# A change to a kernel

A Trainium2 kernel in raw Bass. Each change is traced through the code before it is run; then its result is given, and at the end why.

## The inputs

From the reference program:

~~~python
kernel_name = 'mk_gps_d1_gnn_r8_819f4f'
~~~

The reference program's inputs, by name, type and shape:

~~~text
x: float32 [6250, 256]
src: int32 [100000]
dst: int32 [100000]
L0_gnn_Wq: float32 [256, 256]
L0_gnn_Wk: float32 [256, 256]
L0_gnn_Wv: float32 [256, 256]
L0_gnn_Wo: float32 [256, 256]
L0_gnn_gamma: float32 [256]
L0_gnn_beta: float32 [256]
L0_mix_Wqkv: float32 [256, 768]
L0_mix_Wout: float32 [256, 256]
L0_mix_gamma: float32 [256]
L0_ffn_attention_mask: float32 [8, 1, 1, 512]
L0_ffn_wr: float32 [256, 1]
L0_ffn_br: float32 [1]
L0_ffn_w1: float32 [256, 1024]
L0_ffn_b1: float32 [1024]
L0_ffn_w2: float32 [1024, 256]
L0_ffn_b2: float32 [256]
~~~

## The kernel

This version passes the check below. Parts that the changes do not touch are left out, as marked.

~~~python
from contextlib import ExitStack
import numpy as np
import concourse.bass as bass
from concourse import mybir
F32 = mybir.dt.float32
BF16 = mybir.dt.bfloat16
I32 = mybir.dt.int32
ALU = mybir.AluOpType
ACT = mybir.ActivationFunctionType
AX = mybir.AxisListType.X
P = 128
N, D = 6250, 256
E = 100000
HEADS, DH = 8, 32
FF = 4 * D
NB = -(-N // P)
NLAST = N - (NB - 1) * P
TILES = -(-E // P)
ELAST = E - (TILES - 1) * P
GROUP = 16
QUADS = GROUP // 4
STEPS = -(-(TILES + NB - 1) // GROUP) * GROUP
TURNS = STEPS // GROUP
SROWS = -(-STEPS // P)
SALL = SROWS * P
SCALE = float(DH) ** -0.5
KEEP = max(1, N // 2) - 1
EPS = 1e-5
# ... lines 29 to 40 stand in the diff
    def now(self):
        v = self.base + self.n
        return v if self.turn is None else self.turn * self.per + v
    def inc(self, ins):
        ins.then_inc(self.sem, 1)
        self.n += 1
    def wait(self):
        self.eng.wait_ge(self.sem, self.now())
    def link(self, ins):
        self.inc(ins)
        self.wait()
# ... lines 52 to 59 left out
    def __init__(self, region, at=0):
        self.region, self.at = region, at
# ... lines 62 to 70 left out
        self.first = isinstance(i, int) and self.k < 1
# ... lines 72 to 80 left out
def ds(start, size):
    return bass.ds(start, size)
def need(eng, sem, value):
    if not isinstance(value, int) or value > 0:
        eng.wait_ge(sem, value)
def step_values(nc, m, engine, table, at, n, top):
    return nc.values_load_multi_w_load_instructions(
        m.TAB[table:table + 1, ds(at, n)], engines=bass.OrderedEngineSet([engine]), min_val=0, max_val=top,
        skip_runtime_bounds_check_because="made from a sum of NB - 1 comparisons")[1]
def setup_phase(nc, m, a):
    X = m.ring[:, 0:NB * D].rearrange("p (b c) -> p b c", b=NB)
    take = Carver(m.work)
    by_step = lambda v: v.rearrange("p (r e) -> p r e", r=SROWS)
# ... lines 94 to 100 stand in the diff
    PADI = take(P, I32)
    PASSED = take(SROWS * NB).rearrange("p (r b) -> p r b", r=SROWS)
    DROW, SROW, KEY, MASK, MASK2 = (by_step(take(SROWS * P)) for _ in range(5))
    DINT, SINT = (by_step(take(SROWS * P, I32)) for _ in range(2))
    RELB = by_step(take(SROWS * P // 2, BF16))
# ... lines 106 to 119 left out
    with ExitStack() as ctx:
        sem = lambda n: m.sem(n)
        PT = ctx.enter_context(nc.psum_tensor("PT", [P, 4, 512], F32))
        PC = ctx.enter_context(nc.psum_tensor("PC", [P, 512], F32))
        w_in, e_in, rows_in, end_set, end_in = (sem(n) for n in ("w_in", "e_in", "rows_in", "end_set", "end_in"))
        x_in = [sem(f"x_in{k}") for k in range(PARTS)]
        made, chain, counted, stat_var, stat_std = (sem(n) for n in (
# ... lines 127 to 135 left out
        def _(sp):
# ... lines 137 to 177 left out
        def _(pool):
# ... lines 179 to 210 left out
        def _(act):
# ... lines 212 to 221 left out
            mix = a.L0_mix_Wqkv.rearrange("(k p) n -> p k n", p=P)
# ... lines 223 to 242 left out
        def _(pe):
# ... lines 244 to 256 left out
        def _(dve):
# ... lines 258 to 263 left out
            dve.wait_ge(made, 3)
# ... lines 265 to 267 left out
            nc.vector.tensor_reduce(CUT, BELOW.rearrange("p r b -> p b r"), AX, ALU.add).then_inc(counted, 1)
            dve.wait_ge(counted, 2)
            t.link(nc.vector.tensor_tensor(CUT, PC[:, 0:NB], BLK, ALU.add))
            t.link(nc.vector.tensor_tensor(PASSED, last1(SID).broadcast_to(wide), block_row(CUT), ALU.is_ge))
            t.link(nc.vector.tensor_reduce(BF, PASSED[:, :, 1:NB], AX, ALU.add))
            t.link(nc.vector.tensor_tensor(TF, SID, BF, ALU.subtract))
# ... lines 274 to 287 stand in the diff
            t.link(nc.vector.tensor_scalar(HIGHI, PI, 4, None, ALU.arith_shift_right))
            t.inc(nc.vector.tensor_copy(LOW, LOWI))
# ... lines 290 to 298 left out
            nc.vector.tensor_copy(TABI[0:TABS * SROWS, :], PC[0:TABS * SROWS, P:2 * P]).then_inc(tab_made, 1)
# ... lines 300 to 303 left out
            t.wait()
# ... lines 305 to 349 left out
            t.link(nc.vector.reciprocal(m.rstd[:, :], m.rstd[:, :]))
def projection_phase(nc, m, a):
# ... lines 352 to 358 stand in the diff
    DIAG = take(D).rearrange("p (k c) -> p k c", k=2)
    with ExitStack() as ctx:
        sem = lambda n: m.sem(n)
        pair_sem = lambda n: [m.sem(f"{n}{u}") for u in range(2)]
        PX = ctx.enter_context(nc.psum_tensor("PX", [P, 2, 512], F32))
        PP = ctx.enter_context(nc.psum_tensor("PP", [P, 2, 6 * D], F32))
        xn_made, turned, xt_made, done = (sem(n) for n in ("p_xn", "p_turned", "p_xt", "p_done"))
# ... lines 366 to 372 stand in the diff
        def _(sp):
            def step(i, u):
                c = At(i, u)
                if c.real:
                    sp.wait_ge(xn_made, c.b + 1)
                    sp.dma_start(m.xn_d[ds(c.b * P, P), :], XN[:, c.u, :]).then_inc(xn_out[c.u], 16)
                    sp.wait_ge(xb_made, c.b + 1)
                    sp.dma_start(m.xb_d[ds(c.b * P, P), :], XB[:, c.u, :]).then_inc(xb_out[c.u], 16)
# ... lines 381 to 386 stand in the diff
                    sp.dma_start(m.mk_d[ds(c.b * P, P), :], MK[:, c.u, :]).then_inc(mix_out[c.u], 16)
                c = At(i, u, 3)
                if c.real:
                    sp.wait_ge(q_made, c.b + 1)
                    sp.dma_start(m.qs_d[ds(c.b * P, P), :], QM[:, c.u, :]).then_inc(qs_out[c.u], 16)
# ... lines 392 to 400 left out
        def _(pool):
            def step(i, u):
                c = At(i, u)
                if c.real:
                    if not c.first:
                        pool.wait_ge(xb_out[c.u], c.k * 16)
                    nc.gpsimd.tensor_tensor(XB[:, c.u, :], X[:, ds(c.b * D, D)], m.rows[:, 1, :], ALU.add).then_inc(xb_made, 1)
            staged(pool, step, 0)
        @block.scalar
        def _(act):
            def step(i, u):
                c = At(i, u)
                if c.real:
                    act.wait_ge(turned, c.b + 1)
                    need(act, done, c.b - 1)
                    nc.scalar.activation(XT[:, c.u, :, :], PX[:, c.u, 0:D].rearrange("p (k t) -> p k t", k=2),
                                         ACT.Copy).then_inc(xt_made, 1)
                c = At(i, u, 1)
                if c.real:
                    act.wait_ge(done, c.b + 1)
                    if not c.first:
                        act.wait_ge(mix_out[c.u], c.k * 32)
                    nc.scalar.activation(MV[:, c.u, :], PP[:, c.u, 4 * D:5 * D], ACT.Copy).then_inc(mv_copied, 1)
# ... lines 424 to 430 stand in the diff
                if c.real:
                    act.wait_ge(q_sub, c.b + 1)
                    nc.scalar.activation(QM[:, c.u, :], QM[:, c.u, :], ACT.Exp).then_inc(q_exp, 1)
            staged(act, step, 3)
        @block.tensor
        def _(pe):
            def step(i, u):
                c = At(i, u)
                if c.real:
                    pe.wait_ge(xn_made, c.b + 1)
                    for k in range(2):
                        ins = nc.tensor.transpose(PX[:, c.u, k * P:(k + 1) * P], XN[:, c.u, k * P:(k + 1) * P], m.ident[:, :])
                    ins.then_inc(turned, 1)
                c = At(i, u, 1)
                if c.real:
# ... lines 446 to 448 left out
                    for g in range(3):
                        for k in range(2):
                            ins = nc.tensor.matmul(PP[:, c.u, g * 512:(g + 1) * 512], XT[:, c.u, k, :],
# ... lines 452 to 455 left out
            for k in range(2):
                ins = nc.tensor.transpose(PX[:, 0, k * P:(k + 1) * P], TOP[:, k * P:(k + 1) * P], m.ident[:, :])
            ins.then_inc(top_turned, 1)
            pe.wait_ge(diag_made, 2)
            for k in range(2):
                ins = nc.tensor.matmul(PX[:, 1, k * P:(k + 1) * P], m.ones[:, :], DIAG[:, k, :], start=True, stop=True)
            ins.then_inc(spread, 1)
        @block.vector
        def _(dve):
# ... lines 465 to 467 left out
            def step(i, u):
                c = At(i, u)
                if c.real:
# ... lines 471 to 473 left out
                    nc.vector.tensor_scalar(XN[:, c.u, :], X[:, ds(c.b * D, D)], m.stat[:, ds(c.b, 1), 0], m.rstd[:, ds(c.b, 1)],
                                            ALU.subtract, ALU.mult).then_inc(xn_made, 1)
# ... lines 476 to 483 left out
                if c.real:
# ... lines 485 to 487 left out
                    t.link(nc.vector.tensor_reduce(QR[:, 0, :], q, AX, ALU.max))
                    if not c.first:
                        dve.wait_ge(qs_out[c.u], c.k * 16)
                    nc.vector.tensor_tensor(head(QM[:, c.u, :]), q, over(QR[:, 0, :]), ALU.subtract).then_inc(q_sub, 1)
                    dve.wait_ge(mk_copied, c.b + 1)
# ... lines 493 to 498 stand in the diff
            with dve.Fori(2, NB // 2) as i:
                t.enter(i - 2, 6)
# ... lines 501 to 511 left out
def edge_phase(nc, m, a):
    RING = m.ring.rearrange("p (s c) -> p s c", s=SLOTS)
    take = Carver(m.work)
    spare = Carver(m.WP.rearrange("p k n -> p (k n)"))
    OHT = take(2 * 8 * P).rearrange("p (h j e) -> p h j e", h=2, j=8)
    OH = take(2 * 8 * P).rearrange("p (h j n) -> p h j n", h=2, j=8)
    REL = take(8 * P, BF16).rearrange("p (h j e) -> p h j e", h=2, j=8)
# ... lines 519 to 525 stand in the diff
    RAW, YM, FACTOR = take(4), take(HEADS), take(HEADS)
    TOPS = take(8).rearrange("p (u k) -> p u k", u=2)
# ... lines 528 to 534 stand in the diff
    MIX = NB
# ... lines 536 to 546 stand in the diff
        kv_in = [sem(f"e_kv{k}") for k in range(2 * QUADS)]
        chunk_in = [sem(f"e_chunk{u}") for u in range(2)]
        q_out, mulled, scored, v_mulled, hot = (sem(n) for n in ("e_q", "e_mulled", "e_scored", "e_vmulled", "e_hot"))
        sc_turned, ends_made, ends_spread, subbed, exped, ex_turned = (sem(n) for n in (
            "e_scturned", "e_ends", "e_spread", "e_sub", "e_exp", "e_exturned"))
# ... lines 552 to 558 stand in the diff
        block = ctx.enter_context(nc.Block())
        def turns(eng, turn):
            for i in range(4):
                turn(i, i % 2)
            with eng.Fori(2, MIX // 2) as k:
                for u in range(2):
                    turn(k * 2 + u, u)
            for i in range(MIX // 2 * 2, TURNS + 2):
                turn(i, i % 2)
        def at_most(i, last):
# ... lines 569 to 574 stand in the diff
            return i * (per // 2) + (per - per // 2 * u)
        @block.sync
        def _(sp):
            def load_rel(i, h):
                sp.dma_start(REL[:, h, :, :], m.rel_rows[ds(i * GROUP + 8 * h, 8), :].rearrange("(o s) e -> o s e", o=1)
                             .broadcast_to([P, 8, P])).then_inc(rel_in[h], 16)
# ... lines 581 to 604 stand in the diff
            nc.gpsimd.memset(SAME, 0.0).then_inc(same, 1)
            for g in range(P // DH):
                pool.wait_ge(same, g + 1)
                nc.gpsimd.memset(SAME[g * DH:(g + 1) * DH, g * DH:(g + 1) * DH], 1.0).then_inc(same, 1)
            def turn(i, u):
                if at_most(i, TURNS - 1):
                    pool.wait_ge(idx_made[u], use(i, u, 2))
                    for q in range(QUADS):
                        if at_least(i, 2):
                            pool.wait_ge(v_mulled, i * 4 + (q - 7))
                        pool.sem_inc(passed, 1)
                        for j in range(4 * q, 4 * q + 4):
                            nc.gpsimd.indirect_dma_start(
# ... lines 618 to 627 stand in the diff
        def _(act):
            def index(i, u):
# ... lines 630 to 721 stand in the diff
                nc.tensor.matmul(PS_END, m.same_head[:, :], ENDS.rearrange("p e x -> p (e x)"),
                                 start=True, stop=True).then_inc(ends_spread, 1)
            def turn_weights(c, u):
                pe.wait_ge(exped, c + 1)
                nc.tensor.transpose(PS_EX, EXI[:, 0:P], m.ident[:, :]).then_inc(ex_turned, 1)
            def turn_factor(c, u):
# ... lines 728 to 769 stand in the diff
                ins = nc.tensor.transpose(PQ[:, 0, k * P:(k + 1) * P], CTX[:, k, :], m.ident[:, :])
            ins.then_inc(ctx_turned, 1)
            pe.wait_ge(ctxt_made, 1)
            for k in range(2):
                ins = nc.tensor.matmul(PQ[:, 1, k * D:(k + 1) * D], CTXT[:, k, :], m.Wout[:, k, :], start=True, stop=True)
            ins.then_inc(m_made, 1)
        @block.vector
        def _(dve):
            def hots_t(i, h):
                dve.wait_ge(rel_in[h], i * 16 + 16)
                need(dve, q_out, i * 4 + (2 * h - 2))
                nc.vector.tensor_scalar(OHT[:, h, :, :], REL[:, h, :, :], m.iota_col[:, 0:1], None,
                                        ALU.is_equal).then_inc(hot_t[h], 1)
            def hots(c, h):
                need(dve, stepped, c * GROUP + (8 * h - 8))
                nc.vector.tensor_tensor(OH[:, h, :, :], m.iota_row[:, :].rearrange("p (o n) -> p o n", o=1).broadcast_to([P, 8, P]),
                                        m.REL[:, ds(c * GROUP + 8 * h, 8)].rearrange("p (j o) -> p j o", o=1).broadcast_to([P, 8, P]),
                                        ALU.is_equal).then_inc(hot, 1)
            def multiply(i, u, q):
# ... lines 789 to 791 left out
                nc.vector.tensor_tensor(PR[:, q % 2, :, :], PQ[:, q % 2, :].rearrange("p (j c) -> p j c", j=4),
                                        quad(u, q)[:, :, 0:D], ALU.mult).then_inc(mulled, 1)
            def add_up(i, u, q):
                dve.wait_ge(mulled, i * 4 + (q + 1))
                if q == 0:
                    need(dve, sc_turned, i - 1)
                nc.vector.tensor_reduce(SC[:, u, :].rearrange("p (h j) -> p j h", h=HEADS)[:, 4 * q:4 * q + 4, :],
                                        PR[:, q % 2, :, :].rearrange("p j (h d) -> p j h d", d=DH), AX, ALU.add).then_inc(scored, 1)
# ... lines 800 to 808 stand in the diff
                cut = CT[:, u, CUT0:CUT0 + P + 1]
                t.link(nc.vector.tensor_tensor_scan(TOP, cut[:, 0:P], PS_SC, -BIG, ALU.add, ALU.max))
                t.link(nc.vector.tensor_tensor_scan(TOP[:, ::-1], cut[:, 1:P + 1][:, ::-1], TOP[:, ::-1], -BIG, ALU.add, ALU.max))
                nc.vector.tensor_tensor(ENDS, m.diag[:, :].rearrange("p (o x) -> p o x", o=1).broadcast_to([P, 2, GROUP]),
                                        TOP[:, 0:P:P - 1].rearrange("p (e o) -> p e o", o=1).broadcast_to([P, 2, GROUP]),
                                        ALU.mult).then_inc(ends_made, 1)
            def whole_top(t, c, u):
# ... lines 816 to 829 left out
                t.inc(nc.vector.tensor_tensor(EXI[:, 0:P], PS_SC, TOP, ALU.subtract))
                t.wait()
                dve.sem_inc(subbed, 1)
            def keep_alpha(c):
                dve.wait_ge(exped, c + 1)
# ... lines 835 to 845 stand in the diff
            def turn(i, u):
# ... lines 847 to 865 stand in the diff
                if soft:
                    whole_top(t, c, v)
# ... lines 868 to 889 stand in the diff
            for i in range(4):
                turn(i, i % 2)
            with dve.Fori(2, MIX // 2) as k:
                t.enter(k - 2, 18)
                for u in range(2):
                    turn(k * 2 + u, u)
# ... lines 896 to 903 stand in the diff
            dve.wait_ge(same, P // DH + 1)
            for k in range(2):
                nc.vector.scalar_tensor_tensor(out=CTX[:, k, :], in0=SUM[:, k, 0:P], scalar=RDEN[:, k:k + 1], in1=SAME,
# ... lines 907 to 911 left out
def output_phase(nc, m, a):
    X2 = m.ring[:, 0:NB * D]
    take = Carver(m.work)
    pair = lambda n: take(2 * n).rearrange("p (u c) -> p u c", u=2)
    NI, QI, XB, AI, YG, ZG, BASE = (pair(D) for _ in range(7))
    ATQ = pair(2 * D)
# ... lines 918 to 920 left out
    WM, MEAN = take(2 * D).rearrange("p (k c) -> p k c", k=2), take(2)
    with ExitStack() as ctx:
        sem = lambda n: m.sem(n)
        pair_sem = lambda n: [m.sem(f"{n}{u}") for u in range(2)]
        PT = ctx.enter_context(nc.psum_tensor("POT", [P, 2, 512], F32))
        PO = ctx.enter_context(nc.psum_tensor("POO", [P, 2, 512], F32))
# ... lines 927 to 936 left out
        def _(sp):
# ... lines 938 to 970 left out
        def _(act):
# ... lines 972 to 1006 left out
        def _(pe):
            def step(i, u):
                c = At(i, u)
                if c.real:
# ... lines 1011 to 1015 left out
                    for k in range(2):
                        ins = nc.tensor.transpose(PT[:, c.u, k * P:(k + 1) * P], AI[:, c.u, k * P:(k + 1) * P], m.ident[:, :])
# ... lines 1018 to 1026 left out
                    for k in range(2):
                        ins = nc.tensor.matmul(PO[:, c.u, D:2 * D], ATQ[:, c.u, D + k * P:D + (k + 1) * P], WM[:, k, :],
# ... lines 1029 to 1032 left out
        def _(dve):
# ... lines 1034 to 1095 left out
def feed_forward_phase(nc, m, a):
    KT = -(-KEEP // P)
# ... lines 1098 to 1101 left out
    take, spot = Carver(m.ring), Carver(m.work)
    HOT = take(NB * P).rearrange("p (b q) -> p b q", b=NB)
    LIST = take(NB * 2 * KT).rearrange("p (b k t) -> p b k t", b=NB, k=2)
    XG, BG, TMP, RES = (take(4 * D).rearrange("p (b c) -> p b c", b=4) for _ in range(4))
    W1 = spot(2 * FF).rearrange("p (k n) -> p k n", k=2)
    W2 = spot(2 * FF).rearrange("p (c n) -> p c n", c=8)
    HT = m.work[:, 4096:4096 + 8 * 512].rearrange("p (c t) -> p c t", c=8)
    XT = m.work[:, 4096 + 4096:4096 + 4096 + 1024].rearrange("p (k t) -> p k t", k=2)
    S = [m.work[:, 4096 + 5120 + 64 * k:4096 + 5120 + 64 * k + NB] for k in range(9)]
# ... lines 1111 to 1118 left out
    with ExitStack() as ctx:
        sem = lambda n: m.sem(n)
        PH = ctx.enter_context(nc.psum_tensor("PFH", [P, 4, 512], F32))
        PY = ctx.enter_context(nc.psum_tensor("PFY", [P, 2, 512], F32))
        PX = ctx.enter_context(nc.psum_tensor("PFX", [P, 2, 512], F32))
        PS, PL = PX[:, 0, :], PX[:, 1, :]
# ... lines 1125 to 1157 left out
            def scatter(i, b, n):
                if b == 0:
                    pool.wait_ge(iz, i + 1)
                pool.wait_ge(done, i * 4 + b + 1)
                pool.sem_inc(passed, 1)
                nc.gpsimd.indirect_dma_start(
                    out=a.out[:, :], out_offset=bass.IndirectOffsetOnAxis(ap=IS[0:n, b:b + 1], axis=0),
                    in_=RES[0:n, b, :], in_offset=None).then_inc(out_done[b], 16)
# ... lines 1166 to 1204 left out
        def _(pe):
# ... lines 1206 to 1221 left out
            def turn(i, n):
                for b in range(n):
                    pe.wait_ge(x_in[b], (i + 1) * 16)
                    for k in range(2):
                        ins = nc.tensor.transpose(PX[:, k, b * P:(b + 1) * P], XG[:, b, k * P:(k + 1) * P], m.ident[:, :])
                ins.then_inc(x_turned, 1)
            def hidden(i, n, first):
                pe.wait_ge(x_copied, i * 2 + 2)
                for c in range(8):
                    if c >= 4 or not first:
                        pe.wait_ge(h_act, i * 8 + c - 3)
                    for k in range(2):
                        ins = nc.tensor.matmul(PH[:, c % 4, 0:n], W1[:, k, c * P:(c + 1) * P], XT[:, k, 0:n],
                                               start=(k == 0), stop=(k == 1))
                    ins.then_inc(h_made, 1)
            def out(i, n, first):
                pe.wait_ge(h_act, i * 8 + 8)
                for b in range(n):
                    if b >= 2 or not first:
                        pe.wait_ge(y_taken, i * 4 + b - 1)
                    for c in range(8):
                        ins = nc.tensor.matmul(PY[:, b % 2, 0:D], HT[:, c, b * P:(b + 1) * P], W2[:, c, :],
# ... lines 1244 to 1261 left out
        def _(dve):
# ... lines 1263 to 1378 left out
def build_program(nc, a):
    m = Mem()
# ... lines 1381 to 1387 stand in the diff
        m.rows = sb("row_vectors", [P, 5, D])
        m.REL, m.SRC = sb("relative", [P, STEPS]), sb("source", [P, STEPS])
        m.IDX = sb("index", [P, SLOTS], I32)
        m.TAB = sb("step_tables", [TABS, SALL], I32)
# ... lines 1392 to 1396 left out
        m.weight = sb("weight", [P, NB])
        m.TOPB = sb("mix_k_top", [P, D])
        dram = lambda n, shape, dt=F32: nc.dram_tensor(n, shape, dt, kind="Internal").ap()
        m.dst_rows, m.src_rows = dram("dst_rows", [TILES, P], I32), dram("src_rows", [TILES, P], I32)
# ... lines 1401 to 1407 stand in the diff
            used = []
            m.sem = lambda name: used.append(nc.alloc_semaphore(name)) or used[-1]
# ... lines 1410 to 1428 left out
~~~

## The check

Each version is built for the chip and then run in the instruction-level simulator with its race detector on. The run must end, and the outputs must be finite and agree with the reference within bounds. A version can fail by a data race, a semaphore race, a deadlock, NaN or inf, wrong values, a read of memory that it has not written, or a refusal by the build. The simulator fills memory that was never written with NaN and refuses most reads of bytes that still belong to an earlier tile.

## Change 1, to the kernel above

~~~diff
--- before.py
+++ after.py
@@ -29,12 +29,15 @@
 BIG = 1e30
 HW = DH + 1
 AW = HEADS * HW
+KVW = D + AW
 SLOTS = 2 * GROUP
 BANK = 512
 MARK = 300
 CUT0, EQ0, EQC0, XA0, CW = 0, P + 1, P + 129, P + 136, 2 * P + 136
-TAB_Q, TAB_OPEN, TAB_NEXT, TAB_SHUT, TAB_SLOT = range(5)
-TABS = 5
+TAB_Q, TAB_OPEN, TAB_SHUT = range(3)
+TABS = 3
+A_EXP, A_COPY = 2, 6
+P_END, P_EX, P_F, P_CTX = (0, 2), (1, 2), (2, 0), (3, 2)
 class Tally:
     def __init__(self, eng, sem):
         self.eng, self.sem, self.base, self.n, self.turn, self.per = eng, sem, 0, 0, None, 0
@@ -94,7 +97,8 @@
     ENDI, ENDF = take(SROWS, I32), take(SROWS)
     BELOW = take(SROWS * NB).rearrange("p (r b) -> p r b", r=SROWS)
     CUT, BLK, START = take(NB), take(NB), take(NB)
-    SID, BF, TF, OFF, HALF = (take(SROWS) for _ in range(5))
+    SID, BF, TF, OFF = (take(SROWS) for _ in range(4))
+    THIRD = [take(SROWS) for _ in range(3)]
     TI = take(SROWS, I32)
     TABF = take(TABS * SROWS).rearrange("p (k r) -> p k r", k=TABS)
     TABI = take(P, I32)
@@ -274,14 +278,18 @@
             t.link(nc.vector.tensor_scalar(OFF, TF, float(TILES - 1), 4.0 * NB * P, ALU.is_gt, ALU.mult))
             t.link(nc.vector.tensor_scalar(TF, TF, float(TILES - 1), None, ALU.min))
             nc.vector.tensor_copy(TI, TF).then_inc(tiles_known, 1)
-            t.inc(nc.vector.tensor_reduce(HALF, PASSED[:, :, 2:NB:2], AX, ALU.add))
+            for k in range(3):
+                t.inc(nc.vector.tensor_reduce(THIRD[k], PASSED[:, :, 3 - k:NB:3], AX, ALU.add))
             t.link(nc.vector.scalar_tensor_tensor(out=OFF, in0=BF, scalar=float(-P), in1=OFF, op0=ALU.mult, op1=ALU.add))
-            t.link(nc.vector.scalar_tensor_tensor(out=HALF, in0=HALF, scalar=-2.0, in1=BF, op0=ALU.mult, op1=ALU.add))
+            for k in range(3):
+                t.link(nc.vector.scalar_tensor_tensor(out=THIRD[k], in0=THIRD[k], scalar=-3.0, in1=BF, op0=ALU.mult, op1=ALU.add))
             t.inc(nc.vector.tensor_scalar(TABF[:, TAB_Q, :], BF, 1.0, float(AW), ALU.add, ALU.mult))
-            t.inc(nc.vector.tensor_scalar(TABF[:, TAB_OPEN, :], HALF, float(BANK), None, ALU.mult))
-            t.inc(nc.vector.tensor_scalar(TABF[:, TAB_NEXT, :], HALF, float(-BANK), float(BANK + MARK), ALU.mult, ALU.add))
-            t.inc(nc.vector.tensor_scalar(TABF[:, TAB_SHUT, :], HALF, float(-BANK), float(BANK), ALU.mult, ALU.add))
-            t.link(nc.vector.tensor_scalar(TABF[:, TAB_SLOT, :], BF, float(AW), None, ALU.mult))
+            t.inc(nc.vector.tensor_scalar(THIRD[1], THIRD[1], 1.0, 4.0, ALU.add, ALU.mult))
+            t.inc(nc.vector.tensor_scalar(THIRD[2], THIRD[2], 2.0, None, ALU.add))
+            t.wait()
+            t.inc(nc.vector.tensor_tensor(TABF[:, TAB_OPEN, :], THIRD[0], THIRD[1], ALU.add))
+            t.link(nc.vector.scalar_tensor_tensor(out=TABF[:, TAB_SHUT, :], in0=BF, scalar=4.0 * AW, in1=THIRD[2],
+                                                  op0=ALU.mult, op1=ALU.add))
             dve.sem_inc(tab_known, 1)
             dve.wait_ge(made, 12)
             t.inc(nc.vector.tensor_scalar(LOWI, PI, GROUP - 1, None, ALU.bitwise_and))
@@ -352,7 +360,7 @@
     X = m.ring[:, 0:NB * D]
     take = Carver(m.work)
     pair = lambda n: take(2 * n).rearrange("p (u c) -> p u c", u=2)
-    XN, MK, MV, QM, XB, KV = (pair(n) for n in (D, D, D, D, D, 2 * D))
+    XN, MK, MV, QM, XB, KV = (pair(n) for n in (D, D, D, D, D, KVW))
     XT = pair(D).rearrange("p u (k t) -> p u k t", k=2)
     QR = take(2 * HEADS).rearrange("p (s h) -> p s h", s=2)
     TOP, TOPT = take(D), take(2)
@@ -366,7 +374,7 @@
         mv_copied, kv_copied, mk_copied, maxed = (sem(n) for n in ("p_mv", "p_kv", "p_mk", "p_max"))
         q_sub, q_exp, q_made = (sem(n) for n in ("p_qsub", "p_qexp", "p_qmade"))
         xn_out, xb_out, kv_out, mix_out, qs_out = (pair_sem(n) for n in ("p_xno", "p_xbo", "p_kvo", "p_mixo", "p_qso"))
-        xb_made = sem("p_xb")
+        xb_made, ones_set = sem("p_xb"), sem("p_ones")
         chain, top_turned, diag_made, spread = (m.sem(n) for n in ("p_chain", "p_topt", "p_diag", "p_spread"))
         block = ctx.enter_context(nc.Block())
         @block.sync
@@ -381,6 +389,8 @@
                 c = At(i, u, 1)
                 if c.real:
                     sp.wait_ge(kv_copied, c.b + 1)
+                    if c.first:
+                        sp.wait_ge(ones_set, 1)
                     sp.dma_start(m.kv_d[ds(c.b * P, P), :], KV[:, c.u, :]).then_inc(kv_out[c.u], 16)
                     sp.wait_ge(mk_copied, c.b + 1)
                     sp.dma_start(m.mv_d[ds(c.b * P, P), :], MV[:, c.u, :]).then_inc(mix_out[c.u], 16)
@@ -424,7 +434,9 @@
                     nc.scalar.activation(m.QA[:, ds(c.b * AW + AW, D)], PP[:, c.u, 0:D], ACT.Copy)
                     if not c.first:
                         act.wait_ge(kv_out[c.u], c.k * 16)
-                    nc.scalar.activation(KV[:, c.u, :], PP[:, c.u, D:3 * D], ACT.Copy).then_inc(kv_copied, 1)
+                    nc.scalar.activation(KV[:, c.u, 0:D], PP[:, c.u, D:2 * D], ACT.Copy)
+                    nc.scalar.activation(KV[:, c.u, D:KVW].rearrange("p (h w) -> p h w", w=HW)[:, :, 0:DH],
+                                         PP[:, c.u, 2 * D:3 * D].rearrange("p (h d) -> p h d", d=DH), ACT.Copy).then_inc(kv_copied, 1)
                     need(act, maxed, c.b - 1)
                     nc.scalar.activation(MK[:, c.u, :], PP[:, c.u, 3 * D:4 * D], ACT.Copy).then_inc(mk_copied, 1)
                 c = At(i, u, 2)
@@ -493,6 +505,7 @@
                     need(dve, maxed, c.b)
                     n = NLAST if isinstance(c.b, int) and c.b == NB - 1 else P
                     nc.vector.tensor_tensor(TOP[0:n, :], TOP[0:n, :], MK[0:n, c.u, :], ALU.max).then_inc(maxed, 1)
+            nc.vector.memset(KV[:, :, D:KVW].rearrange("p u (h w) -> p u h w", w=HW)[:, :, :, DH], 1.0).then_inc(ones_set, 1)
             t.link(nc.vector.memset(TOP, -BIG))
             for s in range(4):
                 step(s // 2, s % 2)
@@ -519,7 +532,7 @@
     PR = take(2 * 4 * D).rearrange("p (v j c) -> p v j c", v=2, j=4)
     WV = take(GROUP * AW).rearrange("p (j w) -> p j w", j=GROUP)
     SC = take(2 * P).rearrange("p (u r) -> p u r", u=2)
-    TOP = take(P)
+    TOP, EXT = take(P), take(P)
     EXI = take(P + 1)
     ENDS = take(2 * GROUP).rearrange("p (e x) -> p e x", e=2)
     SPREAD = take(4 * 2 * GROUP).rearrange("p (k x) -> p k x", k=4)
@@ -528,7 +541,7 @@
     ZERO = take(AW // 2, BF16)
     SAME, RDEN = take(P), take(2)
     CT = spare(2 * CW).rearrange("p (u w) -> p u w", u=2)
-    MK, KX = spare(D), spare(D)
+    MK, KX = spare(D), spare(2 * D).rearrange("p (u c) -> p u c", u=2)
     MV = spare(2 * P + 2).rearrange("p (k w) -> p k w", k=2)
     SUM = spare(2 * P + 2).rearrange("p (k w) -> p k w", k=2)
     CTX, CTXT = (spare(2 * P).rearrange("p (k c) -> p k c", k=2) for _ in range(2))
@@ -536,11 +549,10 @@
     with ExitStack() as ctx:
         sem = lambda n: m.sem(n)
         PQ = ctx.enter_context(nc.psum_tensor("PQ", [P, 2, 2 * BANK], F32))
-        PA = ctx.enter_context(nc.psum_tensor("PACC", [P, 2 * BANK], F32))
+        PA = ctx.enter_context(nc.psum_tensor("PACC", [P, 3 * BANK], F32))
         PS = ctx.enter_context(nc.psum_tensor("PSM", [P, BANK], F32))
-        PC = ctx.enter_context(nc.psum_tensor("PCX", [P, BANK], F32))
-        PS_SC, PS_END = PS[:, 0:P], PS[:, P:P + 2 * GROUP]
-        PS_EX, PS_F = PS[:, 160:160 + P], PS[:, 288:288 + HEADS]
+        PS_SC, PS_END, PS_F = PS[:, 0:P], PS[:, P:P + 2 * GROUP], PS[:, 160:160 + HEADS]
+        PS_EX, PS_CTX = PS_SC, PS[:, 168:168 + 2 * P + 2]
         rel_in = [sem(f"e_rel{h}") for h in range(2)]
         hot_t = [sem(f"e_hott{h}") for h in range(2)]
         idx_made = [sem(f"e_idx{u}") for u in range(2)]
@@ -552,7 +564,7 @@
         y_made, f_made, ex_copied, f_copied, rescaled = (sem(n) for n in (
             "e_y", "e_f", "e_excopied", "e_fcopied", "e_rescaled"))
         stepped, shut, zeroed, chain = (sem(n) for n in ("e_stepped", "e_shut", "e_zeroed", "e_chain"))
-        mk_in, mv_in, k_sub, k_exp, ctx_out = (sem(n) for n in ("e_mk", "e_mv", "e_ksub", "e_kexp", "e_ctx"))
+        mk_in, mv_in, k_sub, k_exp, ctx_out, summed = (sem(n) for n in ("e_mk", "e_mv", "e_ksub", "e_kexp", "e_ctx", "e_summed"))
         same, chain_c, ctx_made, ctx_turned, ctxt_made, m_made = (sem(n) for n in (
             "e_same", "e_chainc", "e_cm", "e_ct", "e_ctt", "e_m"))
         passed = sem("e_passed")
@@ -569,6 +581,8 @@
             return not isinstance(i, int) or i <= last
         def at_least(i, first):
             return not isinstance(i, int) or i >= first
+        def bank(v):
+            return nc.s_assert_within(v * BANK, 0, 2 * BANK, skip_runtime_bounds_check_because="made modulo 3")
         def quad(u, q):
             return RING[:, u * GROUP + 4 * q:u * GROUP + 4 * q + 4, :]
         def use(i, u, per):
@@ -581,24 +595,31 @@
             def load_chunk(i, u):
                 sp.dma_start(CT[:, u, :], m.chunk_d[ds(i * GROUP, GROUP), :].rearrange("(o j) w -> o j w", o=1)
                              .broadcast_to([HEADS, GROUP, CW])).then_inc(chunk_in[u], 16)
-            def load_mix(i):
+            def load_key(i):
                 sp.dma_start(MK, m.mk_d[ds(i * P, P), :]).then_inc(mk_in, 16)
+            def load_value(i):
                 sp.dma_start(MV[:, :, 0:P], m.mv_d[ds(i * P, P), :].rearrange("p (k c) -> p k c", k=2)).then_inc(mv_in, 16)
             def turn(i, u):
-                for h in range(2):
-                    if at_most(i, TURNS - 2):
-                        sp.wait_ge(hot_t[h], i + 1)
-                        load_rel(i + 1, h)
+                if at_most(i, TURNS - 2):
+                    sp.wait_ge(hot_t[0], i + 1)
+                    load_rel(i + 1, 0)
                 if at_least(i, 1) and at_most(i, TURNS - 2):
-                    need(sp, f_copied, i)
+                    sp.wait_ge(f_made, i)
                     load_chunk(i + 1, 1 - u)
+                if at_least(i, 1) and at_most(i, MIX - 1):
+                    sp.wait_ge(ctx_out, i)
+                    load_value(i)
+                if at_most(i, TURNS - 2):
+                    sp.wait_ge(hot_t[1], i + 1)
+                    load_rel(i + 1, 1)
                 if at_most(i, MIX - 2):
-                    sp.wait_ge(ctx_out, i + 1)
-                    load_mix(i + 1)
+                    sp.wait_ge(k_sub, i + 1)
+                    load_key(i + 1)
             for h in range(2):
                 load_rel(0, h)
                 load_chunk(h, h)
-            load_mix(0)
+            load_key(0)
+            load_value(0)
             turns(sp, turn)
         @block.gpsimd
         def _(pool):
@@ -618,10 +639,6 @@
                                 out=RING[:, u * GROUP + j, :], out_offset=None, in_=m.kv_d[:, :],
                                 in_offset=bass.IndirectOffsetOnAxis(ap=m.IDX[:, u * GROUP + j:u * GROUP + j + 1], axis=0)
                             ).then_inc(kv_in[u * QUADS + q], 16)
-                if at_most(i, MIX - 1):
-                    pool.wait_ge(mk_in, i * 16 + 16)
-                    need(pool, ctx_out, i)
-                    nc.gpsimd.tensor_tensor(KX, MK, m.TOPB[:, :], ALU.subtract).then_inc(k_sub, 1)
             pool.wait_ge(same, P // DH + 1)
             turns(pool, turn)
         @block.scalar
@@ -630,92 +647,94 @@
                 need(act, mulled, i * 4 - 4)
                 nc.scalar.activation(m.IDX[:, u * GROUP:(u + 1) * GROUP], m.SRC[:, ds(i * GROUP, GROUP)],
                                      ACT.Copy).then_inc(idx_made[u], 2)
-            def close(c, q, banks, slots):
-                for j in range(4):
-                    s = c * GROUP + (4 * q + j)
-                    need(act, stepped, s)
-                    nc.scalar.activation(m.QA[:, ds(slots[4 * (q % 2) + j], AW)], PA[:, ds(banks[4 * (q % 2) + j], AW)],
-                                         ACT.Copy).then_inc(shut, 1)
-            def tables(c, h):
-                return [step_values(nc, m, mybir.EngineType.Activation, table, c * GROUP + 8 * h, 8, top)
-                        for table, top in ((TAB_SHUT, BANK), (TAB_SLOT, (NB - 1) * AW))]
+            def ends_of(c, h):
+                return step_values(nc, m, mybir.EngineType.Activation, TAB_SHUT, c * GROUP + 8 * h, 8, NB * AW * 4)
+            def close(c, s, w):
+                need(act, stepped, c * GROUP + s)
+                nc.scalar.activation(m.QA[:, ds(w // 4, AW)], PA[:, ds(bank(w % 4), AW)], ACT.Copy).then_inc(shut, 1)
             def turn(i, u):
+                late, soft = at_least(i, 2), at_least(i, 1) and at_most(i, TURNS)
+                c = i - 1
+                w = ends_of(i - 2, 1) if late else None
                 if at_most(i, TURNS - 2):
                     index(i + 1, 1 - u)
-                if at_least(i, 2):
-                    banks, slots = tables(i - 2, 1)
-                    close(i - 2, 2, banks, slots)
-                    close(i - 2, 3, banks, slots)
-                if at_least(i, 1) and at_most(i, TURNS):
-                    c = i - 1
+                if late:
+                    for s in range(A_EXP):
+                        close(i - 2, 8 + s, w[s])
+                if soft:
                     act.wait_ge(subbed, c + 1)
                     nc.scalar.activation(EXI, EXI, ACT.Exp, scale=SCALE).then_inc(exped, 1)
+                if at_least(i, 1) and at_most(i, MIX):
+                    act.wait_ge(k_sub, i)
+                    nc.scalar.activation(KX[:, 1 - u, :], KX[:, 1 - u, :], ACT.Exp).then_inc(k_exp, 1)
+                if late:
+                    for s in range(A_EXP, A_COPY):
+                        close(i - 2, 8 + s, w[s])
+                if soft:
                     act.wait_ge(ex_turned, c + 1)
-                    need(act, stepped, c * GROUP)
-                    nc.scalar.activation(WV.rearrange("p j (h w) -> p h j w", w=HW)[:, :, :, DH],
-                                         PS_EX.rearrange("p (h j) -> p h j", h=HEADS), ACT.Copy).then_inc(ex_copied, 1)
+                    need(act, v_mulled, c * 4)
+                    nc.scalar.activation(EXT, PS_EX, ACT.Copy).then_inc(ex_copied, 1)
+                if late:
+                    for s in range(A_COPY, 8):
+                        close(i - 2, 8 + s, w[s])
+                w = ends_of(c, 0) if soft else None
+                if soft:
                     act.wait_ge(f_made, c + 1)
                     need(act, rescaled, c)
                     nc.scalar.activation(FACTOR, PS_F, ACT.Copy).then_inc(f_copied, 1)
-                    banks, slots = tables(c, 0)
-                    close(c, 0, banks, slots)
-                if at_most(i, MIX - 1):
-                    act.wait_ge(k_sub, i + 1)
-                    nc.scalar.activation(KX, KX, ACT.Exp).then_inc(k_exp, 1)
-                if at_least(i, 1) and at_most(i, TURNS):
-                    close(i - 1, 1, banks, slots)
+                    for s in range(4):
+                        close(c, s, w[s])
+                if soft:
+                    for s in range(4, 8):
+                        close(c, s, w[s])
             index(0, 0)
             turns(act, turn)
             act.wait_ge(stepped, STEPS)
-            nc.scalar.activation(m.QA[:, NB * AW:(NB + 1) * AW], PA[:, (NB - 1) % 2 * BANK:(NB - 1) % 2 * BANK + AW],
+            nc.scalar.activation(m.QA[:, NB * AW:(NB + 1) * AW], PA[:, (NB - 1) % 3 * BANK:(NB - 1) % 3 * BANK + AW],
                                  ACT.Copy).then_inc(shut, 1)
         @block.tensor
         def _(pe):
-            def expand(i, q, j, block_of):
+            def expand(i, q, j, start):
+                if j == 0:
+                    if q % 2 == 0:
+                        pe.wait_ge(hot_t[q // 2], i + 1)
+                    need(pe, mulled, i * 4 + (q - 1))
                 ins = nc.tensor.matmul(PQ[:, q % 2, j * D:(j + 1) * D], OHT[:, q // 2, 4 * (q % 2) + j, :],
-                                       m.QA[:, ds(block_of[4 * (q % 2) + j], D)], start=True, stop=True)
+                                       m.QA[:, ds(start, D)], start=True, stop=True)
                 if j == 3:
                     ins.then_inc(q_out, 1)
-            def begin_expand(i, q):
-                if q % 2 == 0:
-                    pe.wait_ge(hot_t[q // 2], i + 1)
-                need(pe, mulled, i * 4 + (q - 1))
-            def scatter(c, q, j, open_bank):
+            def scatter(c, q, j, v):
                 if j == 0:
                     pe.wait_ge(v_mulled, c * 4 + (q + 1))
                     if q % 2 == 0:
                         pe.wait_ge(hot, c * 2 + (q // 2 + 1))
                     if q == 0:
                         pe.wait_ge(rescaled, c + 1)
-                nc.tensor.matmul(PA[:, ds(open_bank[4 * (q % 2) + j], AW)], OH[:, q // 2, 4 * (q % 2) + j, :],
+                nc.tensor.matmul(PA[:, ds(bank(v % 4), AW)], OH[:, q // 2, 4 * (q % 2) + j, :],
                                  WV[:, 4 * q + j, :], start=False, stop=False, skip_group_check=True)
-            def mark(c, q, j, next_bank):
-                pe.wait_ge(shut, c * GROUP + (4 * q + j + 1))
-                nc.tensor.matmul(PA[:, ds(next_bank[4 * (q % 2) + j], 1)], ZERO[0:1, 0:P], ZERO[0:1, 0:1],
+            def mark(c, q, j, v):
+                need(pe, shut, c * GROUP + (4 * q + j))
+                nc.tensor.matmul(PA[:, ds(bank(v // 4) + MARK, 1)], ZERO[0:1, 0:P], ZERO[0:1, 0:1],
                                  start=True, stop=True, skip_group_check=True).then_inc(stepped, 1)
-            def values(table, s, h, top):
-                return step_values(nc, m, mybir.EngineType.PE, table, s * GROUP + 8 * h, 8, top)
-            def slot(grow, block_of, sums, open_bank, next_bank, then=None, later=None):
+            def rows_of(i, h):
+                return step_values(nc, m, mybir.EngineType.PE, TAB_Q, i * GROUP + 8 * h, 8, NB * AW)
+            def banks_of(c, h):
+                return step_values(nc, m, mybir.EngineType.PE, TAB_OPEN, c * GROUP + 8 * h, 8, 10)
+            def slot(grow, sums, at, to, extra):
                 if grow:
-                    begin_expand(*grow)
-                    expand(*grow, 0, block_of)
-                if then:
-                    then()
-                if later:
-                    if grow:
-                        expand(*grow, 1, block_of)
-                    later()
+                    expand(*grow, 0, at[0])
                 for j in range(4):
+                    if j in extra:
+                        extra[j]()
                     if sums:
-                        scatter(*sums, j, open_bank)
-                    k = j + 2 if later else j + 1
-                    if grow and k < 4:
-                        expand(*grow, k, block_of)
+                        scatter(*sums, j, to[j])
+                    if grow and j < 3:
+                        expand(*grow, j + 1, at[j + 1])
                     if sums:
-                        mark(*sums, j, next_bank)
+                        mark(*sums, j, to[j])
             def turn_scores(c, u):
                 pe.wait_ge(scored, c * 4 + 4)
-                need(pe, f_copied, c)
+                need(pe, summed, min(c, MIX) if isinstance(c, int) else c)
                 nc.tensor.transpose(PS_SC, SC[:, u, :], m.ident[:, :]).then_inc(sc_turned, 1)
             def spread_ends(c):
                 pe.wait_ge(ends_made, c + 1)
@@ -728,42 +747,48 @@
                 pe.wait_ge(y_made, c + 1)
                 pe.wait_ge(ex_copied, c + 1)
                 nc.tensor.matmul(PS_F, CT[:, u, XA0:XA0 + P], YM, start=True, stop=True).then_inc(f_made, 1)
-            def context(i):
+            def context(i, u):
                 n = NLAST if isinstance(i, int) and i == MIX - 1 else P
                 pe.wait_ge(k_exp, i + 1)
                 pe.wait_ge(mv_in, i * 16 + 16)
+                pe.wait_ge(f_copied, i + 1)
                 for k in range(2):
-                    ins = nc.tensor.matmul(PC[:, k * (P + 1):(k + 1) * (P + 1)], KX[0:n, k * P:(k + 1) * P], MV[0:n, k, :],
-                                           start=(isinstance(i, int) and i == 0 and k == 0), stop=False, skip_group_check=True)
+                    ins = nc.tensor.matmul(PS_CTX[:, k * (P + 1):(k + 1) * (P + 1)], KX[0:n, u, k * P:(k + 1) * P], MV[0:n, k, :],
+                                           start=True, stop=True)
                 ins.then_inc(ctx_out, 1)
             def turn(i, u):
-                k_part = at_most(i, TURNS - 1)
+                k_part, more = at_most(i, TURNS - 1), at_most(i, TURNS - 2)
                 late, soft = at_least(i, 2), at_least(i, 1) and at_most(i, TURNS)
-                block_of = values(TAB_Q, i, 1, NB * AW) if k_part else None
-                open_bank = values(TAB_OPEN, i - 2, 1, BANK) if late else None
-                next_bank = values(TAB_NEXT, i - 2, 1, BANK + MARK) if late else None
-                slot((i, 2) if k_part else None, block_of, (i - 2, 2) if late else None, open_bank, next_bank,
-                     (lambda: turn_scores(i - 1, 1 - u)) if soft else None)
-                slot((i, 3) if k_part else None, block_of, (i - 2, 3) if late else None, open_bank, next_bank,
-                     (lambda: spread_ends(i - 1)) if soft else None)
-                more = at_most(i, TURNS - 2)
-                block_of = values(TAB_Q, i + 1, 0, NB * AW) if more else None
-                open_bank = values(TAB_OPEN, i - 1, 0, BANK) if soft else None
-                next_bank = values(TAB_NEXT, i - 1, 0, BANK + MARK) if soft else None
-                slot((i + 1, 0) if more else None, block_of, (i - 1, 0) if soft else None, open_bank, next_bank,
-                     (lambda: turn_weights(i - 1, 1 - u)) if soft else None,
-                     (lambda: turn_factor(i - 1, 1 - u)) if soft else None)
-                slot((i + 1, 1) if more else None, block_of, (i - 1, 1) if soft else None, open_bank, next_bank,
-                     (lambda: context(i)) if at_most(i, MIX - 1) else None)
+                mix = at_least(i, 1) and at_most(i, MIX)
+                c, v = i - 1, 1 - u
+                grow = [(i, 2), (i, 3)] if k_part else [None, None]
+                grow += [(i + 1, 0), (i + 1, 1)] if more else [None, None]
+                sums = [(i - 2, 2), (i - 2, 3)] if late else [None, None]
+                sums += [(c, 0), (c, 1)] if soft else [None, None]
+                extra = [{}, {}, {}, {}]
+                at = rows_of(i, 1) if k_part else None
+                to = banks_of(i - 2, 1) if late else None
+                if soft:
+                    turn_scores(c, v)
+                    extra[P_END[0]][P_END[1]] = lambda: spread_ends(c)
+                    extra[P_EX[0]][P_EX[1]] = lambda: turn_weights(c, v)
+                    extra[P_F[0]][P_F[1]] = lambda: turn_factor(c, v)
+                if mix:
+                    extra[P_CTX[0]][P_CTX[1]] = lambda: context(c, v)
+                slot(grow[0], sums[0], at and at[0:4], to and to[0:4], extra[0])
+                at2 = rows_of(i + 1, 0) if more else None
+                slot(grow[1], sums[1], at and at[4:8], to and to[4:8], extra[1])
+                to2 = banks_of(c, 0) if soft else None
+                slot(grow[2], sums[2], at2 and at2[0:4], to2 and to2[0:4], extra[2])
+                slot(grow[3], sums[3], at2 and at2[4:8], to2 and to2[4:8], extra[3])
             pe.wait_ge(zeroed, 1)
-            for k in range(2):
+            for k in range(3):
                 nc.tensor.matmul(PA[:, k * BANK:k * BANK + AW], ZERO[0:1, 0:P], ZERO[0:1, 0:AW], start=True, stop=False,
                                  skip_group_check=True)
-            block_of = values(TAB_Q, 0, 0, NB * AW)
+            at = rows_of(0, 0)
             for q in range(2):
-                begin_expand(0, q)
                 for j in range(4):
-                    expand(0, q, j, block_of)
+                    expand(0, q, j, at[4 * q + j])
             turns(pe, turn)
             pe.wait_ge(ctx_made, 2)
             for k in range(2):
@@ -800,9 +825,18 @@
             def weigh(c, u, q):
                 dve.wait_ge(ex_copied, c + 1)
                 need(dve, stepped, c * GROUP + (4 * q + 4 - GROUP))
-                w = WV[:, 4 * q:4 * q + 4, :].rearrange("p j (h w) -> p j h w", w=HW)
-                nc.vector.tensor_tensor(w[:, :, :, 0:DH], quad(u, q)[:, :, D:2 * D].rearrange("p j (h d) -> p j h d", d=DH),
-                                        w[:, :, :, DH:HW].broadcast_to([P, 4, HEADS, DH]), ALU.mult).then_inc(v_mulled, 1)
+                nc.vector.tensor_tensor(WV[:, 4 * q:4 * q + 4, :].rearrange("p j (h w) -> p j h w", w=HW),
+                                        quad(u, q)[:, :, D:KVW].rearrange("p j (h w) -> p j h w", w=HW),
+                                        EXT.rearrange("p (h j o) -> p j h o", h=HEADS, o=1)[:, 4 * q:4 * q + 4, :, :]
+                                        .broadcast_to([P, 4, HEADS, HW]), ALU.mult).then_inc(v_mulled, 1)
+            def context_key(i, u):
+                dve.wait_ge(mk_in, i * 16 + 16)
+                need(dve, ctx_out, i - 1)
+                nc.vector.tensor_tensor(KX[:, u, :], MK, m.TOPB[:, :], ALU.subtract).then_inc(k_sub, 1)
+            def context_sum(i):
+                dve.wait_ge(ctx_out, i + 1)
+                need(dve, summed, i)
+                nc.vector.tensor_tensor(SUM, SUM, PS_CTX.rearrange("p (k w) -> p k w", k=2), ALU.add).then_inc(summed, 1)
             def local_top(t, c, u):
                 dve.wait_ge(sc_turned, c + 1)
                 dve.wait_ge(chunk_in[u], use(c, u, 16))
@@ -835,11 +869,12 @@
                 need(dve, f_made, c)
                 nc.vector.scalar_tensor_tensor(out=YM, in0=m.pick[:, 0, :], scalar=EXI[:, P:P + 1], in1=m.pick[:, 1, :],
                                                op0=ALU.mult, op1=ALU.add).then_inc(y_made, 1)
-            def rescale(c):
+            def open_bank(c):
+                return step_values(nc, m, mybir.EngineType.DVE, TAB_OPEN, c * GROUP, 1, 10)[0]
+            def rescale(c, v):
                 dve.wait_ge(f_copied, c + 1)
                 need(dve, stepped, c * GROUP)
-                bank = step_values(nc, m, mybir.EngineType.DVE, TAB_OPEN, c * GROUP, 1, BANK)[0]
-                live = PA[:, ds(bank, AW)].rearrange("p (h w) -> p h w", w=HW)
+                live = PA[:, ds(bank(v % 4), AW)].rearrange("p (h w) -> p h w", w=HW)
                 nc.vector.tensor_tensor(live, live, FACTOR.rearrange("p (h o) -> p h o", o=1).broadcast_to([P, HEADS, HW]),
                                         ALU.mult).then_inc(rescaled, 1)
             t = Tally(dve, chain)
@@ -847,19 +882,13 @@
                 k_part, more = at_most(i, TURNS - 1), at_most(i, TURNS - 2)
                 late, soft = at_least(i, 2), at_least(i, 1) and at_most(i, TURNS)
                 c, v = i - 1, 1 - u
+                mix = at_least(i, 1) and at_most(i, MIX)
                 if k_part:
                     multiply(i, u, 0)
                 if soft:
-                    add_up(c, v, 3)
-                if late:
-                    weigh(i - 2, u, 2)
-                if more:
-                    hots_t(i + 1, 0)
+                    local_top(t, c, v)
                 if k_part:
                     multiply(i, u, 1)
-                if soft:
-                    local_top(t, c, v)
-                if k_part:
                     add_up(i, u, 0)
                 if late:
                     weigh(i - 2, u, 3)
@@ -868,22 +897,33 @@
                 if k_part:
                     multiply(i, u, 2)
                     add_up(i, u, 1)
+                if more:
+                    hots_t(i + 1, 0)
                 if soft:
+                    opened = open_bank(c)
+                    hots(c, 0)
                     keep_alpha(c)
-                    hots(c, 0)
-                    rescale(c)
                     weigh(c, v, 0)
+                    rescale(c, opened)
                 if k_part:
                     multiply(i, u, 3)
                     add_up(i, u, 2)
                 if soft:
                     weigh(c, v, 1)
+                    hots(c, 1)
+                if k_part:
+                    add_up(i, u, 3)
+                if soft:
+                    weigh(c, v, 2)
+                if mix:
+                    context_sum(c)
                 if more:
                     hots_t(i + 1, 1)
-                if soft:
-                    hots(c, 1)
+                if at_most(i, MIX - 1):
+                    context_key(i, u)
             nc.vector.memset(ZERO, 0.0).then_inc(zeroed, 1)
             t.inc(nc.vector.memset(TOPS, 0.0))
+            t.inc(nc.vector.memset(SUM, 0.0))
             t.link(nc.vector.memset(MV[:, :, P], 1.0))
             hots_t(0, 0)
             hots_t(0, 1)
@@ -896,8 +936,7 @@
                 t.leave(MIX // 2 - 2)
             for i in range(MIX // 2 * 2, TURNS + 2):
                 turn(i, i % 2)
-            dve.wait_ge(ctx_out, MIX)
-            t.link(nc.vector.tensor_copy(SUM, PC[:, 0:2 * P + 2].rearrange("p (k w) -> p k w", k=2)))
+            dve.wait_ge(summed, MIX)
             for k in range(2):
                 t.inc(nc.vector.reciprocal(RDEN[:, k:k + 1], SUM[:, k, P:P + 1]))
             t.wait()
@@ -1381,7 +1420,7 @@
     with ExitStack() as ctx:
         sb = lambda n, shape, dt=F32: ctx.enter_context(nc.sbuf_tensor(n, shape, dt))
         m.QA = sb("block_rows", [P, (NB + 1) * AW])
-        m.ring = sb("ring", [P, SLOTS * 2 * D])
+        m.ring = sb("ring", [P, SLOTS * KVW])
         m.work = sb("work", [P, 12800])
         m.WP = sb("w_project", [P, 2, 6 * D])
         m.Wo, m.Wout, m.Wmix = sb("w_o", [P, 2, D]), sb("w_out", [P, 2, D]), sb("w_mix", [P, 2, D])
@@ -1401,7 +1440,7 @@
         m.rel_rows = dram("rel_rows", [STEPS, P], BF16)
         m.ends_d, m.chunk_d = dram("row_ends", [SALL + 1, 3]), dram("chunk_tables", [SALL, CW])
         m.tab_d = dram("step_tables_d", [TABS * SROWS, P], I32)
-        m.kv_d = dram("kv_rows", [NB * P, 2 * D])
+        m.kv_d = dram("kv_rows", [NB * P, KVW])
         m.mk_d, m.mv_d, m.xn_d, m.xb_d, m.qs_d, m.xn2_d = (dram(n, [NB * P, D]) for n in (
             "mix_k_rows", "mix_v_rows", "xn_rows", "xb_rows", "mix_q_rows", "xn2_rows"))
         for phase in (setup_phase, projection_phase, edge_phase, output_phase, feed_forward_phase):
~~~

### Trace

1. Hunks in order.
 - Constants: KVW=D+AW=520; three step tables; slot positions P_END, P_EX, P_F, P_CTX.
 - Setup: HALF becomes THIRD[0..2]; TAB_OPEN and TAB_SHUT become packed codes.
 - Projection: KV rows are 520 wide, with a ones column set under `ones_set`; ACT writes K and V separately.
 - Edge buffers: EXT added, KX doubled, PA three banks, PCX removed, PS_EX aliased to PS_SC, PS_CTX put in PS, semaphore `summed` added.
 - SP: load_mix split. Pool: key subtraction removed. ACT, PE and DVE: turns reordered; `mark` waits for one close fewer; SUM accumulates in SBUF.
 - Ring and kv_d are widened.

2. Sizes. N=6250 gives NB=49 and NLAST=106; TILES=782, STEPS=832, TURNS=52, SROWS=7, MIX=49. PSUM holds PQ 4, PA 3 and PS 1 banks: 8. PS columns end at 168+258=426, under 512. Edge words in work: 2048+2048+1024+2048+4224+256+128+128+129+32+128+4+8+8+8+132+128+2=12483 of 12800. Spare: 784+256+512+258+258+512=2580 of 3072. Setup carving gains 14 words for THIRD and loses 14 in TABF.

3. Whole SBUF per partition. The ring grows 1024 bytes to 66560. QA 52800, work 51200, WP 12288, the three W tensors 6144, rows 5120, REL and SRC 6656, IDX 128, TAB 3584, TOPB 1024 and weight 196 bring it to 205700. The other small allocations are not printed; identity, ones, iota, same_head, stat and rstd at their used shapes are about 2.6 KB, and the rest about 1.9 KB. That is near 210200, under the about 208 KiB that the Trainium skill's SBUF page leaves. No overflow is shown.

4. Are the packed codes right? THIRD[0] counts passed blocks 3,6,..48, which is floor(BF/3); times -3 plus BF gives BF%3. THIRD[1] yields (BF+1)%3-1, then +1 and times 4. THIRD[2] yields (BF+2)%3-2, then +2. For BF=0: OPEN=0+4=4 and SHUT=2. BF=1: OPEN=1+8=9. BF=2: OPEN=2+0=2. BF=48: SHUT=4*264*48+2=50690, below top 51744. `w // 4` is at most 12936, and 12936+264=13200=(NB+1)*AW. Bank offset 1024+300+1 fits 1536. Links and the `t.wait()` before TAB_OPEN order the reads of THIRD. Codes hold.

5. Who writes the ones before the row goes out? DVE memsets column DH of each head in both KV halves and incs `ones_set`; SP waits for it in the first steps. ACT writes only `[:, :, 0:DH]` and columns 0:256, so the ones are never overwritten. Both ACT copies precede `kv_copied` on a strict FIFO queue. All 520 columns have writers, and gathers copy 520 into a ring slot of 520.

6. EXT and weigh. In0 is [P,4,8,33] and EXT is broadcast from [P,4,8,1]; w=32 sees 1.0 and yields the weight itself, as the denominator needs. ACT rewrites EXT after v_mulled c*4, so after weigh(c-1,3), which sits early in DVE turn i and does not await this EXT. DVE order q=0,1,2 in one turn and 3 in the next keeps the count c*4+q+1. WV reuse for q=3 waits stepped c*16, i.e. all of group c-1.

7. Three accumulators: can `mark` clear a bank that ACT still reads? In block B, scatter writes B, close reads B-1 and mark touches B+1 (mod 3). mark(s) waits only for closes before s, so close(s) may run beside scatter(s+1). That writes at most B+1, which is not B-1 modulo 3. mark(s+1) touches B+2=B-1 only after shut>=s+1, hence after close(s). Across a group edge, rescale(c) may run beside close(c,0): bank B against B-1, always different. close(c,s>0) needs a mark behind rescaled. Closed for the bank-by-quadrant rule of the PSUM page.

8. Accumulation bits. `mark` uses start=True on column 300, clearing the next bank's bits but not its 264 data columns; the first scatter in the next block overwrites, later ones add. Rescale before that meets stale but initialised values, since three ZERO matmuls wrote all banks. close(0,0) has no stepped wait, yet ACT has waited f_made 1, issued after those matmuls; the TensorE page states matmuls complete in program order.

9. PS is shared by scores, ends, weights, factor and context: does PE meet a reader? PS_EX over PS_SC waits exped, after subbed, after DVE's last PS_SC read. turn_factor waits ex_copied. context waits f_copied. turn_scores waits summed=min(c,49), so context c-1 has been read. After mixing, c=50 has no new context: scored 204 comes from add_up(50,3), behind rescale(49), which waited f_copied 50. c=51 works alike. Each context matmul is a lone start=True group, so bank-wide clearing harms no sum.

10. Does the interleaving deadlock at middle turn i=10 (c=9)? PE turns scores after scored 40, which DVE ended in turn 9. Marks 8 and 9 of group 8 need closes 7 and 8; spread_ends follows local_top(9). ACT gives closes 8 and 9 before `subbed`, so mark 10 passes. Mark 11 needs close 10, after exp, after whole_top(9); DVE reaches that with multiply(10,0..1), whose q_out came in PE turn 9, and weigh(8,3), needing old stepped 128. k_sub 10 came at the end of DVE turn 9. Closes 10..13 let PE reach turn_weights; close 14 follows EXT, so mark 15 passes.

11. Continuing: expand(11,0) needs hot_t[0] 12 and mulled 43, both before keep_alpha's dependants. turn_factor needs y_made. f_copied frees rescale(9), then scatter(9,0). multiply(10,3) and weigh(9,1) precede slot 3. context(9) needs k_exp 10, mv_in 160 and f_copied 10, all earlier; DVE context_sum then continues. No cycle.

12. Loads. load_chunk(i+1) waits f_made i: PE's CT read is done, and DVE reads precede y_made. load_value(i) waits ctx_out i. load_key(i+1) waits k_sub i+1. KX[u] is rewritten after ctx_out i-1, i.e. context(i-2). SP's second load_rel follows ctx_out i, while DVE needs it only after context_sum(i-1). MV's ones reach PE through k_sub and k_exp.

13. Ends. SUM is memset and linked before context_sum; each addition waits summed i. i=49 handles c=48 with an integer, so n=106. Turn 53 drains steps 8..15 of group 51. The final copy uses bank 48%3=0, the bank last opened. Added Tally increments lie outside loops, and local_top and whole_top keep their links, so 18 per loop still holds.

14. Weighing. The riskiest access is close(s) beside a mark that waits for one close fewer; three-bank rotation and `need(pe, shut, c * GROUP + (4 * q + j))` close it. Residual risk lies in unprinted lines and register expressions `%` and `//`. The forecast is a pass.

Verdict before the run: it passes the check (chance of passing: 82 in 100).

### Result

The version failed with a data race.

~~~text
RaceCondition: Single-core race (core 0)
WRITE(block_rows) without proper synchronization with prior op WRITE(block_rows) which is Activation instruction #373, but this WRITE is only synchronized with Activation instructions through #372.
Prior Instruction I-1949 : ACT Activation out=[dt.float32@block_rows_set:R[Activation_tmp_1947][[13200, 128], [1, 264]]] in=[dt.float32@PACC_set:R[Activation_tmp_1941][[1536, 128], [1, 264]], 0, 1, 0] func=ActivationFunctionType.Copy  update:S[e_shut]++1
Current Instruction I-1965 : ACT Activation out=[dt.float32@block_rows_set:R[Activation_tmp_1963][[13200, 128], [1, 264]]] in=[dt.float32@PACC_set:R[Activation_tmp_1957][[1536, 128], [1, 264]], 0, 1, 0] func=ActivationFunctionType.Copy  update:S[e_shut]++1
~~~

## Trying a fix

The message names two ACT copies into `block_rows`, tile `m.QA`, each incrementing `e_shut`: the earlier, I-1949, is Activation #373, and the later, I-1965, is ordered only through #372. Both are `close` copies. TAB_SHUT gives the target slot BF*AW, so neighbouring steps of one block write the same 264 columns. Before, mark(s-1) waited for `shut` s and close(s) for `stepped` s, so PE ordered close(s) behind close(s-1). Now `need(pe, shut, c * GROUP + (4 * q + j))` makes mark(s-1) wait only for s-1, which leaves close(s-1) uncounted. Step 7 tested that shorter wait on PSUM banks alone. A repair must order each close behind the preceding one; a wait in `close` itself does so and leaves `mark` its slack. The final QA copy uses slot 49, which no close writes.

~~~diff
--- before.py
+++ after.py
@@ -651,4 +651,5 @@
                 return step_values(nc, m, mybir.EngineType.Activation, TAB_SHUT, c * GROUP + 8 * h, 8, NB * AW * 4)
             def close(c, s, w):
+                need(act, shut, c * GROUP + s)
                 need(act, stepped, c * GROUP + s)
                 nc.scalar.activation(m.QA[:, ds(w // 4, AW)], PA[:, ds(bank(w % 4), AW)], ACT.Copy).then_inc(shut, 1)
~~~

Before close(s), `shut` must reach s, which counts closes 0 to s-1, so the earlier write to the slot has finished. Those increments come from earlier ACT instructions, so the wait adds no cycle and no storage. PE's uncounted increment from close(s) follows the counted ones, as it did before the patch. Three-bank rotation still separates close(s) from mark(s). The remaining risk is a second fault hidden behind the first, in the reordered DVE turns or the shared PS bank; a pass is expected. Chance of passing: 86 in 100.

The patched version passed the check.

The run confirms that the wait for `shut` cures the fault for the check; the patched version was not run on a chip. The program's data movement is unchanged, and `mark` keeps its relaxed wait and the third bank. Given up is the overlap of one `close` with the next, across different blocks too, where the columns of `m.QA` differ. The try's "must order each close behind the preceding one" asks for more than the message does: only closes of one block write the same columns.

## Why change 1 failed

The rule comes from the message: a later ACT write must be synchronized with an earlier one to the same bytes, and queue order alone does not count.

By the code, a chip likely gets right data: repeated closes of block B copy the unchanged bank (B-1) mod 3 to the same row, while scatters and rescale go to bank B and `mark` to bank B+1.

On a chip. Only the checker objects to this; by the code and the pages no harm to the result on a chip follows (not run).

The trace in hindsight. Step 7 went wrong. It examined the weakened wait and found that "close(s) may run beside scatter(s+1)", but tested only the PSUM side, the banks that `mark` and `scatter` touch. It never asked where `close` writes. Step 14 repeated this by naming the close beside a mark as the riskiest access and resting on "three-bank rotation".

The unchecked assumption was that consecutive copies on ACT need no order between their own outputs. The printed line was enough to raise the question: `nc.scalar.activation(m.QA[:, ds(w // 4, AW)], ...)` has the same `w // 4` for every step of one block.

The PSUM conclusion of step 7 and the code arithmetic of step 4 agree with the printed lines, and the patched version leaves both as they were.

To carry over. When a wait on another engine's counter is relaxed or removed, follow the chain back to the engine that increments it, and check whether its own accesses to the same bytes were ordered only through that round trip.
